# Entity-indicator matrix times transposed W, scaled by inverse row sums

A Trainium2 kernel in raw Bass, and a series of changes to it. Each change is traced through the code, then its result is given.

The kernel multiplies transposed `x_t` by `w_t` over 12500 entity rows: a head of 128 and 84 rows, then 12 blocks of 8 tiles of 128 rows, double-buffered in two slots of `x_sb` and `w_raw`. ScalarE and VectorE split each fp32 weight block into three bf16 parts in `w_parts`, and TensorE multiplies the top bf16 halves of x by those parts and a ones column into eight PSUM banks, so that column 384 holds the row sum. Meanwhile VectorE and ScalarE check that the low halves of x are zero, into columns of `low_max`; if one is not, an fp32 path recomputes the output. The last block arrives in four pieces of 256 users, whose banks ScalarE and VectorE add up and scale into `y`, which the sync stream stores. Semaphore counts order every hand-over between engines and DMAs.

## The reference

~~~python
import numpy as np
import jax
import jax.numpy as jnp
def _softmax(x, axis=-1):
    return jax.nn.softmax(x, axis=axis)
def _gelu(x):
    return jax.nn.gelu(x, approximate=True)
def _silu(x):
    return jax.nn.silu(x)
def _sigmoid(x):
    return jax.nn.sigmoid(x)
def _layernorm(x, axis=-1, eps=1e-05):
    m = jnp.mean(x, axis=axis, keepdims=True)
    v = jnp.var(x, axis=axis, keepdims=True)
    return (x - m) / jnp.sqrt(v + eps)
def _scatter_add(tgt, idx, src, axis=0):
    return tgt.at[idx].add(src)
def _segment_sum(src, seg, n):
    return jax.ops.segment_sum(src, seg, n)
kernel_name = 'mk_rec_standalone_d1_rec_r8_a2f685'
def setup_inputs(seed: int=0):
    np.random.seed(seed)
    _w = jnp.asarray
    def _rec_inputs():
        import jax
        import jax.numpy as jnp
        _rk = jax.random.key(seed)
        r_entity_idxs = jax.random.bernoulli(jax.random.fold_in(_rk, 1), 0.5, (1024, 12500)).astype(jnp.float32)
        return r_entity_idxs
    r_entity_idxs = _rec_inputs()
    def _L0_rec_setup():
        import jax, jax.numpy as jnp
        import numpy as np
        BATCH = 256
        N_ENTITIES = 12500
        LATENT = 128
        key = jax.random.key(seed)
        k1, k2 = jax.random.split(key)
        entity_idxs = jax.random.randint(k1, (BATCH, N_ENTITIES), 0, 2).astype(jnp.float32)
        W = jax.random.normal(k2, (LATENT, N_ENTITIES), dtype=jnp.float32) * (1.0 / np.sqrt(N_ENTITIES))
        return {'entity_idxs': entity_idxs, 'W': W}
    _L0_rec_all = _L0_rec_setup()
    _L0_rec_in = {k: v for k, v in _L0_rec_all.items() if k in ('W',)}
    del _L0_rec_all
    return {'r_entity_idxs': r_entity_idxs, 'L0_rec_W': _L0_rec_in['W']}
def reference(r_entity_idxs, L0_rec_W):
    import jax
    import jax.numpy as jnp
    def _L0_rec_ref(entity_idxs, W):
        import jax, jax.numpy as jnp
        import numpy as np
        BATCH = 256
        N_ENTITIES = 12500
        LATENT = 128
        entities = jnp.einsum('be,le->bl', entity_idxs, W)
        s = jnp.sum(entity_idxs, axis=1)
        s_safe = jnp.where(s != 0, s, 1.0)
        scale = jnp.where(s != 0, 1.0 / s_safe, 1.0)
        return entities * scale[:, None]
    y = _L0_rec_ref(r_entity_idxs, L0_rec_W)
    return y
_drawn_inputs = setup_inputs
def setup_inputs(seed=0):
    import zlib
    import numpy as np
    out = dict(_drawn_inputs(seed))
    spreads = {}
    factors = {}
    for name, (base, spread) in spreads.items():
        noise = np.random.default_rng([zlib.crc32(name.encode()), seed]).standard_normal(out[name].shape)
        drawn = base * np.exp(spread * noise) if base else spread * noise
        out[name] = jnp.asarray(drawn.astype(out[name].dtype))
    for name, factor in factors.items():
        out[name] = (out[name] * factor).astype(out[name].dtype)
    return out
~~~

## The kernel

This version passes the check below.

~~~python
from contextlib import ExitStack
import concourse.bass as bass
from concourse import mybir
F32 = mybir.dt.float32
BF16 = mybir.dt.bfloat16
U16 = mybir.dt.uint16
I32 = mybir.dt.int32
ALU = mybir.AluOpType
ACT = mybir.ActivationFunctionType
AX = mybir.AxisListType
P = 128
T = 8
CHUNK = 2
CHUNKS = T // CHUNK
SLOTS = 2
LOW, TOP = 0, 1
PARTS = 3
PIECE = 2
def rec_kernel(nc, x_t, w_t, out):
    E, B = x_t.shape
    L = w_t.shape[1]
    BANKS = B // P
    PIECES = BANKS // PIECE
    USERS = PIECE * P
    BLOCKS = E // (P * T)
    head_rows = E - BLOCKS * P * T
    head = [(r, min(P, head_rows - r)) for r in range(0, head_rows, P)]
    HEAD = len(head)
    ONES = PARTS * L
    N = ONES + 1
    LAST_COL = BLOCKS * CHUNKS
    CHECKS = LAST_COL + 2 * (PIECES - 1) + CHUNKS
    assert BLOCKS % 2 == 0 and BLOCKS >= 4 and HEAD == 2 and N < 512 and B % USERS == 0
    x_blocks = x_t[head_rows:E, :].rearrange("(n p j) b -> n p j b", p=P, j=T)
    w_blocks = w_t[head_rows:E, :].rearrange("(n p j) l -> n p j l", p=P, j=T)
    with ExitStack() as ctx:
        def sb(name, shape, dt):
            return ctx.enter_context(nc.sbuf_tensor(name, shape, dt))
        def sem(name):
            return ctx.enter_context(nc.semaphore(name))
        x_sb = sb("x_sb", [P, SLOTS, T, B], F32)
        w_raw = sb("w_raw", [P, SLOTS, T, L], F32)
        w_rest = sb("w_rest", [P, T, L], F32)
        w_parts = sb("w_parts", [P, SLOTS, T, N], BF16)
        low_max = sb("low_max", [P, CHECKS], F32)
        act_out = sb("act_out", [P, 2, CHUNK * B], BF16)
        any_low = sb("any_low", [P, 1], BF16)
        one = sb("one", [P, 1], BF16)
        inexact = sb("inexact", [1, 1], I32)
        row_sum = sb("row_sum", [P, BANKS, 3], F32)
        y_sum = sb("y_sum", [P, BANKS, L], F32)
        y = sb("y", [P, BANKS, L], F32)
        w_full = sb("w_full", [P, SLOTS, T, L + 1], F32)
        acc = ctx.enter_context(nc.psum_tensor("acc", [P, BANKS, 512], F32))
        x_top = x_sb[:, :, :, :].bitcast(BF16).rearrange("p s j (b h) -> p s j b h", h=2)[:, :, :, :, TOP]
        x_low = x_sb[:, :, :, :].bitcast(U16).rearrange("p s j (b h) -> p s j b h", h=2)[:, :, :, :, LOW]
        w_top = w_raw[:, :, :, :].bitcast(BF16).rearrange("p s j (l h) -> p s j l h", h=2)[:, :, :, :, TOP]
        rest_top = w_rest[:, :, :].bitcast(BF16).rearrange("p j (l h) -> p j l h", h=2)[:, :, :, TOP]
        def part(s, k, rows=P, tiles=slice(0, T)):
            return w_parts[0:rows, s, tiles, k * L:(k + 1) * L]
        WHOLE = [(P, slice(0, T))]
        SHORT = [(rows, slice(k, k + 1)) for k, (_, rows) in enumerate(head)]
        def chunk(c):
            return slice(c * CHUNK, (c + 1) * CHUNK)
        def users(q):
            return slice(q * USERS, (q + 1) * USERS)
        x_in = [[sem(f"x_in_{s}_{c}") for c in range(CHUNKS)] for s in range(SLOTS)]
        w_in = [sem(f"w_in_{s}") for s in range(SLOTS)]
        x_head_in = [sem(f"x_head_in_{k}") for k in range(HEAD)]
        w_head_in = sem("w_head_in")
        piece_in = [sem(f"piece_in_{q}") for q in range(PIECES - 1)]
        ones_set = sem("ones_set")
        hi_done = sem("hi_done")
        rest_done = sem("rest_done")
        mid_done = sem("mid_done")
        split_done = sem("split_done")
        products_done = sem("products_done")
        dve_checked = sem("dve_checked")
        act_checked = sem("act_checked")
        bank_full = sem("bank_full")
        lo_out = sem("lo_out")
        mid_added = sem("mid_added")
        sum_step = sem("sum_step")
        y_summed = sem("y_summed")
        y_ready = sem("y_ready")
        y_out = sem("y_out")
        low_known = sem("low_known")
        low_summed = sem("low_summed")
        path_known = sem("path_known")
        full_in = [sem(f"full_in_{s}") for s in range(SLOTS)]
        full_used = sem("full_used")
        full_bank = sem("full_bank")
        full_step = sem("full_step")
        full_inverse = sem("full_inverse")
        full_ready = sem("full_ready")
        full_out = sem("full_out")
        block = ctx.enter_context(nc.Block())
        @block.gpsimd
        def _(pool):
            nc.gpsimd.memset(w_parts[:, :, :, ONES:N], 1.0)
            nc.gpsimd.memset(w_full[:, :, :, L:L + 1], 1.0)
            nc.gpsimd.memset(one[:, :], 1.0)
            nc.gpsimd.memset(low_max[:, :], 0.0).then_inc(ones_set, 1)
        @block.sync
        def _(sp):
            def load_w(m, s):
                sp.dma_start(w_raw[:, s, :, :].rearrange("p j l -> p (j l)"),
                             w_blocks[m - 1].rearrange("p j l -> p (j l)")).then_inc(w_in[s], 16)
            def load_x(m, s, c):
                sp.dma_start(x_sb[:, s, chunk(c), :].rearrange("p j b -> p (j b)"),
                             x_blocks[m - 1, :, chunk(c), :].rearrange("p j b -> p (j b)")).then_inc(x_in[s][c], 16)
            def free_chunk(m, c):
                sp.wait_ge(products_done, m * CHUNKS + c + 1)
                sp.wait_ge(act_checked if c % 2 else dve_checked, m * CHUNKS + c + 1)
            for k, (row, rows) in enumerate(head):
                sp.dma_start(w_raw[0:rows, 0, k, :], w_t[row:row + rows, :]).then_inc(w_head_in, 16)
            for k, (row, rows) in enumerate(head):
                sp.dma_start(x_sb[0:rows, 0, k, :], x_t[row:row + rows, :]).then_inc(x_head_in[k], 16)
            load_w(1, 1)
            load_x(1, 1, 0)
            load_x(1, 1, 1)
            sp.wait_ge(split_done, 1)
            load_w(2, 0)
            load_x(1, 1, 2)
            load_x(1, 1, 3)
            with sp.Fori(1, BLOCKS // 2) as i:
                for s in range(SLOTS):
                    m = 2 * i + s
                    sp.wait_ge(split_done, m)
                    load_w(m + 1, 1 - s)
                    for c in range(CHUNKS):
                        free_chunk(m - SLOTS, c)
                        load_x(m, s, c)
            for c in range(CHUNKS):
                free_chunk(BLOCKS - SLOTS, c)
            for q in range(PIECES - 1):
                sp.dma_start(x_sb[:, 0, :, users(q)], x_blocks[BLOCKS - 1, :, :, users(q)]).then_inc(piece_in[q], 16)
            for c in range(CHUNKS):
                sp.dma_start(x_sb[:, 0, chunk(c), users(PIECES - 1)],
                             x_blocks[BLOCKS - 1, :, chunk(c), users(PIECES - 1)]).then_inc(x_in[0][c], 16)
            for q in range(PIECES):
                sp.wait_ge(y_ready, (q + 1) * PIECE)
                sp.dma_start(out[users(q), :].rearrange("(b p) l -> p b l", p=P),
                             y[:, q * PIECE:(q + 1) * PIECE, :]).then_inc(y_out, 16)
            sp.wait_ge(path_known, 1)
            with sp.If(sp.value_load(inexact[0:1, 0:1], min_val=0, max_val=1) != 0):
                def load_full(n, s):
                    sp.dma_start(w_full[:, s, :, 0:L], w_blocks[n]).then_inc(full_in[s], 16)
                    sp.dma_start(x_sb[:, s, :, :], x_blocks[n]).then_inc(full_in[s], 16)
                load_full(0, 0)
                load_full(1, 1)
                with sp.Fori(1, BLOCKS // 2) as i:
                    for s in range(SLOTS):
                        sp.wait_ge(full_used, 2 * i + s - 1)
                        load_full(2 * i + s, s)
                sp.wait_ge(full_used, BLOCKS - 1)
                for k, (row, rows) in enumerate(head):
                    sp.dma_start(w_full[0:rows, 0, k, 0:L], w_t[row:row + rows, :]).then_inc(full_in[0], 16)
                    sp.dma_start(x_sb[0:rows, 0, k, :], x_t[row:row + rows, :]).then_inc(full_in[0], 16)
                sp.wait_ge(y_out, 16 * PIECES)
                sp.wait_ge(full_ready, BANKS)
                sp.dma_start(out.rearrange("(b p) l -> p b l", p=P), y[:, :, :]).then_inc(full_out, 16)
                sp.wait_ge(full_out, 16)
            sp.wait_ge(y_out, 16 * PIECES)
        @block.scalar
        def _(act):
            def hi(s, shape=WHOLE):
                for rows, tiles in shape:
                    op = nc.scalar.activation(part(s, 0, rows, tiles), w_top[0:rows, s, tiles, :], ACT.Copy)
                op.then_inc(hi_done, 1)
            def mid(m, s, shape=WHOLE):
                act.wait_ge(rest_done, m + 1)
                for rows, tiles in shape:
                    op = nc.scalar.activation(part(s, 1, rows, tiles), rest_top[0:rows, tiles, :], ACT.Copy)
                op.then_inc(mid_done, 1)
            def low_sum(low, rows, buf, col, count):
                tiles, n = low.shape[1:]
                nc.scalar.activation(act_out[0:rows, buf, 0:tiles * n].rearrange("p (j b) -> p j b", j=tiles), low,
                                     ACT.Copy, accum_out=low_max[0:rows, bass.ds(col, 1)]).then_inc(act_checked, count)
            def check(m, s, c, landed):
                act.wait_ge(act_checked, m * CHUNKS + c - 3)
                act.wait_ge(x_in[s][c], landed)
                low_sum(x_low[:, s, chunk(c), :], P, c // 2, m * CHUNKS + c, 2)
            def step(m, s, x_landed, w_landed):
                act.wait_ge(w_in[1 - s], w_landed)
                act.wait_ge(products_done, m * CHUNKS)
                hi(1 - s)
                check(m, s, 1, x_landed)
                mid(m + 1, 1 - s)
                check(m, s, 3, x_landed)
            act.wait_ge(w_head_in, 16 * HEAD)
            hi(0, SHORT)
            mid(0, 0, SHORT)
            act.wait_ge(ones_set, 1)
            act.wait_ge(x_head_in[1], 16)
            low_sum(x_low[0:head[1][1], 0, 1:2, :], head[1][1], 0, 1, CHUNKS)
            act.wait_ge(w_in[1], 16)
            hi(1)
            mid(1, 1)
            with act.Fori(0, BLOCKS // 2 - 1) as i:
                step(2 * i + 1, 1, 16 * (i + 1), 16 * (i + 1))
                step(2 * i + 2, 0, 16 * (i + 1), 16 * (i + 2))
            step(BLOCKS - 1, 1, 16 * (BLOCKS // 2), 16 * (BLOCKS // 2))
            def lo_to_sbuf(b):
                act.wait_ge(bank_full, b + 1)
                nc.scalar.activation(y_sum[:, b, :], acc[:, b, 2 * L:3 * L], ACT.Copy).then_inc(lo_out, 1)
            def scale(b):
                act.wait_ge(y_summed, b + 1)
                nc.scalar.activation(y[:, b, :], y_sum[:, b, :], ACT.Copy,
                                     scale=row_sum[:, b, 2:3]).then_inc(y_ready, 1)
            for q in range(PIECES - 1):
                act.wait_ge(act_checked, LAST_COL - 2 + q)
                act.wait_ge(piece_in[q], 16)
                low_sum(x_low[:, 0, T // 2:T, users(q)], P, q % 2, LAST_COL + 2 * q + 1, 1)
                for b in range(q * PIECE, (q + 1) * PIECE):
                    lo_to_sbuf(b)
                    scale(b)
            for c in (1, 3):
                act.wait_ge(act_checked, LAST_COL + PIECES - 3 + c // 2)
                act.wait_ge(x_in[0][c], 16 * (BLOCKS // 2))
                low_sum(x_low[:, 0, chunk(c), users(PIECES - 1)], P, (PIECES - 1 + c // 2) % 2,
                        LAST_COL + 2 * (PIECES - 1) + c, 1)
            for b in range(BANKS - PIECE, BANKS):
                lo_to_sbuf(b)
            for b in range(BANKS - PIECE, BANKS):
                scale(b)
        @block.vector
        def _(dve):
            def rest(m, s, shape=WHOLE):
                dve.wait_ge(hi_done, m + 1)
                for rows, tiles in shape:
                    op = nc.vector.tensor_tensor(w_rest[0:rows, tiles, :], w_raw[0:rows, s, tiles, :],
                                                 part(s, 0, rows, tiles), ALU.subtract)
                op.then_inc(rest_done, 1)
            def lo(m, s, shape=WHOLE):
                dve.wait_ge(mid_done, m + 1)
                for rows, tiles in shape:
                    op = nc.vector.tensor_tensor(part(s, 2, rows, tiles), w_rest[0:rows, tiles, :],
                                                 part(s, 1, rows, tiles), ALU.subtract)
                op.then_inc(split_done, 1)
            def low_largest(low, rows, col, count):
                nc.vector.tensor_reduce(low_max[0:rows, bass.ds(col, 1)], low, AX.XY, ALU.max).then_inc(
                    dve_checked, count)
            def check(m, s, c, landed):
                dve.wait_ge(x_in[s][c], landed)
                low_largest(x_low[:, s, chunk(c), :], P, m * CHUNKS + c, 2)
            def step(m, s, x_landed):
                dve.wait_ge(split_done, m + 1)
                rest(m + 1, 1 - s)
                check(m, s, 0, x_landed)
                lo(m + 1, 1 - s)
                check(m, s, 2, x_landed)
            rest(0, 0, SHORT)
            lo(0, 0, SHORT)
            dve.wait_ge(ones_set, 1)
            dve.wait_ge(x_head_in[0], 16)
            low_largest(x_low[0:head[0][1], 0, 0:1, :], head[0][1], 0, CHUNKS)
            dve.wait_ge(split_done, 1)
            rest(1, 1)
            lo(1, 1)
            with dve.Fori(0, BLOCKS // 2 - 1) as i:
                step(2 * i + 1, 1, 16 * (i + 1))
                step(2 * i + 2, 0, 16 * (i + 1))
            step(BLOCKS - 1, 1, 16 * (BLOCKS // 2))
            def inverse_row_sum(b, s, stepped):
                nc.vector.tensor_scalar(row_sum[:, b, 0:1], s, 0.0, None, ALU.is_equal).then_inc(stepped, 1)
                dve.wait_ge(stepped, 2 * b + 1)
                nc.vector.tensor_tensor(row_sum[:, b, 1:2], s, row_sum[:, b, 0:1], ALU.add).then_inc(stepped, 1)
                dve.wait_ge(stepped, 2 * b + 2)
                return nc.vector.reciprocal(row_sum[:, b, 2:3], row_sum[:, b, 1:2])
            for q in range(PIECES):
                if q < PIECES - 1:
                    dve.wait_ge(piece_in[q], 16)
                    low_largest(x_low[:, 0, 0:T // 2, users(q)], P, LAST_COL + 2 * q, 1)
                else:
                    for c in (0, 2):
                        dve.wait_ge(x_in[0][c], 16 * (BLOCKS // 2))
                        low_largest(x_low[:, 0, chunk(c), users(q)], P, LAST_COL + 2 * q + c, 1)
                for b in range(q * PIECE, (q + 1) * PIECE):
                    dve.wait_ge(bank_full, b + 1)
                    dve.wait_ge(lo_out, b + 1)
                    nc.vector.tensor_tensor(y_sum[:, b, :], acc[:, b, L:2 * L], y_sum[:, b, :],
                                            ALU.add).then_inc(mid_added, 1)
                    inverse_row_sum(b, acc[:, b, ONES:N], sum_step)
                    dve.wait_ge(mid_added, b + 1)
                    nc.vector.tensor_tensor(y_sum[:, b, :], acc[:, b, 0:L], y_sum[:, b, :],
                                            ALU.add).then_inc(y_summed, 1)
            dve.wait_ge(act_checked, LAST_COL + PIECES + 1)
            dve.wait_ge(dve_checked, LAST_COL + PIECES + 1)
            nc.vector.tensor_reduce(any_low[:, :], low_max[:, :], AX.X, ALU.max).then_inc(low_known, 1)
            dve.wait_ge(low_summed, 1)
            nc.vector.tensor_scalar(inexact[0:1, 0:1], acc[0:1, 0, N:N + 1], 0.0, None,
                                    ALU.is_gt).then_inc(path_known, 1)
            dve.wait_ge(path_known, 1)
            with dve.If(dve.value_load(inexact[0:1, 0:1], min_val=0, max_val=1) != 0):
                dve.wait_ge(y_out, 16 * PIECES)
                for b in range(BANKS):
                    dve.wait_ge(full_bank, b + 1)
                    inverse_row_sum(b, acc[:, b, L:L + 1], full_step).then_inc(full_inverse, 1)
                    dve.wait_ge(full_inverse, b + 1)
                    nc.vector.tensor_scalar(y[:, b, :], acc[:, b, 0:L], row_sum[:, b, 2:3], None,
                                            ALU.mult).then_inc(full_ready, 1)
        @block.tensor
        def _(pe):
            def product(s, j, rows, b, first=False, last=False):
                return nc.tensor.matmul(acc[:, b, 0:N], x_top[0:rows, s, j, b * P:(b + 1) * P],
                                        w_parts[0:rows, s, j, :], start=first, stop=last)
            def step(m, s, x_landed):
                pe.wait_ge(split_done, m + 1)
                for c in range(CHUNKS):
                    pe.wait_ge(x_in[s][c], x_landed)
                    for j in range(c * CHUNK, (c + 1) * CHUNK):
                        for b in range(BANKS):
                            mm = product(s, j, P, b)
                    mm.then_inc(products_done, 1)
            pe.wait_ge(ones_set, 1)
            pe.wait_ge(split_done, 1)
            for k, (row, rows) in enumerate(head):
                pe.wait_ge(x_head_in[k], 16)
                for b in range(BANKS):
                    mm = product(0, k, rows, b, first=k == 0)
            mm.then_inc(products_done, CHUNKS)
            with pe.Fori(0, BLOCKS // 2 - 1) as i:
                step(2 * i + 1, 1, 16 * (i + 1))
                step(2 * i + 2, 0, 16 * (i + 1))
            step(BLOCKS - 1, 1, 16 * (BLOCKS // 2))
            pe.wait_ge(split_done, BLOCKS + 1)
            for q in range(PIECES - 1):
                pe.wait_ge(piece_in[q], 16)
                for b in range(q * PIECE, (q + 1) * PIECE):
                    for j in range(T):
                        mm = product(0, j, P, b, last=j == T - 1)
                    mm.then_inc(bank_full, 1)
            for c in range(CHUNKS):
                pe.wait_ge(x_in[0][c], 16 * (BLOCKS // 2))
                for b in range(BANKS - PIECE, BANKS):
                    for j in range(c * CHUNK, (c + 1) * CHUNK):
                        mm = product(0, j, P, b, last=j == T - 1)
                    if c == CHUNKS - 1:
                        mm.then_inc(bank_full, 1)
            pe.wait_ge(low_known, 1)
            nc.tensor.matmul(acc[0:1, 0, N:N + 1], any_low[:, :], one[:, :], start=True,
                             stop=True).then_inc(low_summed, 1)
            pe.wait_ge(path_known, 1)
            with pe.If(pe.value_load(inexact[0:1, 0:1], min_val=0, max_val=1) != 0):
                def product_full(s, j, rows, b, first, last):
                    return nc.tensor.matmul(acc[:, b, 0:L + 1], x_sb[0:rows, s, j, b * P:(b + 1) * P],
                                            w_full[0:rows, s, j, :], start=first, stop=last)
                def multiply_full(s, landed, first):
                    pe.wait_ge(full_in[s], landed)
                    for j in range(T):
                        for b in range(BANKS):
                            mm = product_full(s, j, P, b, first and j == 0, False)
                    mm.then_inc(full_used, 1)
                multiply_full(0, 32, True)
                multiply_full(1, 32, False)
                with pe.Fori(1, BLOCKS // 2) as i:
                    for s in range(SLOTS):
                        multiply_full(s, 32 * i + 32, False)
                pe.wait_ge(full_in[0], 32 * (BLOCKS // 2) + 32 * HEAD)
                for b in range(BANKS):
                    for k, (row, rows) in enumerate(head):
                        mm = product_full(0, k, rows, b, False, k == HEAD - 1)
                    mm.then_inc(full_bank, 1)
def kernel(r_entity_idxs, L0_rec_W):
    import numpy as np
    import concourse.bacc as bacc
    from concourse.bass_utils import run_bass_kernel_spmd
    nc = bacc.Bacc("TRN2", target_bir_lowering=False, num_devices=1)
    arrays = {"x_t": np.ascontiguousarray(np.asarray(r_entity_idxs).T),
              "w_t": np.ascontiguousarray(np.asarray(L0_rec_W).T)}
    x_t = nc.dram_tensor("x_t", arrays["x_t"].shape, F32, kind="ExternalInput").ap()
    w_t = nc.dram_tensor("w_t", arrays["w_t"].shape, F32, kind="ExternalInput").ap()
    out = nc.dram_tensor("out", (x_t.shape[1], w_t.shape[1]), F32, kind="ExternalOutput").ap()
    rec_kernel(nc, x_t, w_t, out)
    result = run_bass_kernel_spmd(nc, [arrays], core_ids=[0])
    return result.results[0]["out"]
~~~

## The check

Each version is built for the chip and then run in the instruction-level simulator with its race detector on. The run must end, and the outputs must be finite and agree with the reference within bounds. A version can fail by a data race (a PSUM bank conflict among them), a semaphore race, a deadlock, NaN or inf, wrong values, a read of memory that it has not written, or a refusal by the build. The simulator fills memory that was never written with NaN and refuses most reads of bytes that still belong to an earlier tile.

## Change 1, to the kernel above

~~~diff
--- before.py
+++ after.py
@@ -56,10 +56,8 @@
         x_low = x_sb[:, :, :, :].bitcast(U16).rearrange("p s j (b h) -> p s j b h", h=2)[:, :, :, :, LOW]
         w_top = w_raw[:, :, :, :].bitcast(BF16).rearrange("p s j (l h) -> p s j l h", h=2)[:, :, :, :, TOP]
         rest_top = w_rest[:, :, :].bitcast(BF16).rearrange("p j (l h) -> p j l h", h=2)[:, :, :, TOP]
-        def part(s, k, rows=P, tiles=slice(0, T)):
-            return w_parts[0:rows, s, tiles, k * L:(k + 1) * L]
-        WHOLE = [(P, slice(0, T))]
-        SHORT = [(rows, slice(k, k + 1)) for k, (_, rows) in enumerate(head)]
+        def part(s, tiles, k):
+            return w_parts[:, s, 0:tiles, k * L:(k + 1) * L]
         def chunk(c):
             return slice(c * CHUNK, (c + 1) * CHUNK)
         def users(q):
@@ -164,15 +162,11 @@
             sp.wait_ge(y_out, 16 * PIECES)
         @block.scalar
         def _(act):
-            def hi(s, shape=WHOLE):
-                for rows, tiles in shape:
-                    op = nc.scalar.activation(part(s, 0, rows, tiles), w_top[0:rows, s, tiles, :], ACT.Copy)
-                op.then_inc(hi_done, 1)
-            def mid(m, s, shape=WHOLE):
+            def hi(tiles, s):
+                nc.scalar.activation(part(s, tiles, 0), w_top[:, s, 0:tiles, :], ACT.Copy).then_inc(hi_done, 1)
+            def mid(tiles, m, s):
                 act.wait_ge(rest_done, m + 1)
-                for rows, tiles in shape:
-                    op = nc.scalar.activation(part(s, 1, rows, tiles), rest_top[0:rows, tiles, :], ACT.Copy)
-                op.then_inc(mid_done, 1)
+                nc.scalar.activation(part(s, tiles, 1), rest_top[:, 0:tiles, :], ACT.Copy).then_inc(mid_done, 1)
             def low_sum(low, rows, buf, col, count):
                 tiles, n = low.shape[1:]
                 nc.scalar.activation(act_out[0:rows, buf, 0:tiles * n].rearrange("p (j b) -> p j b", j=tiles), low,
@@ -184,19 +178,19 @@
             def step(m, s, x_landed, w_landed):
                 act.wait_ge(w_in[1 - s], w_landed)
                 act.wait_ge(products_done, m * CHUNKS)
-                hi(1 - s)
+                hi(T, 1 - s)
                 check(m, s, 1, x_landed)
-                mid(m + 1, 1 - s)
+                mid(T, m + 1, 1 - s)
                 check(m, s, 3, x_landed)
             act.wait_ge(w_head_in, 16 * HEAD)
-            hi(0, SHORT)
-            mid(0, 0, SHORT)
+            hi(HEAD, 0)
+            mid(HEAD, 0, 0)
             act.wait_ge(ones_set, 1)
             act.wait_ge(x_head_in[1], 16)
             low_sum(x_low[0:head[1][1], 0, 1:2, :], head[1][1], 0, 1, CHUNKS)
             act.wait_ge(w_in[1], 16)
-            hi(1)
-            mid(1, 1)
+            hi(T, 1)
+            mid(T, 1, 1)
             with act.Fori(0, BLOCKS // 2 - 1) as i:
                 step(2 * i + 1, 1, 16 * (i + 1), 16 * (i + 1))
                 step(2 * i + 2, 0, 16 * (i + 1), 16 * (i + 2))
@@ -226,18 +220,14 @@
                 scale(b)
         @block.vector
         def _(dve):
-            def rest(m, s, shape=WHOLE):
+            def rest(tiles, m, s):
                 dve.wait_ge(hi_done, m + 1)
-                for rows, tiles in shape:
-                    op = nc.vector.tensor_tensor(w_rest[0:rows, tiles, :], w_raw[0:rows, s, tiles, :],
-                                                 part(s, 0, rows, tiles), ALU.subtract)
-                op.then_inc(rest_done, 1)
-            def lo(m, s, shape=WHOLE):
+                nc.vector.tensor_tensor(w_rest[:, 0:tiles, :], w_raw[:, s, 0:tiles, :], part(s, tiles, 0),
+                                        ALU.subtract).then_inc(rest_done, 1)
+            def lo(tiles, m, s):
                 dve.wait_ge(mid_done, m + 1)
-                for rows, tiles in shape:
-                    op = nc.vector.tensor_tensor(part(s, 2, rows, tiles), w_rest[0:rows, tiles, :],
-                                                 part(s, 1, rows, tiles), ALU.subtract)
-                op.then_inc(split_done, 1)
+                nc.vector.tensor_tensor(part(s, tiles, 2), w_rest[:, 0:tiles, :], part(s, tiles, 1),
+                                        ALU.subtract).then_inc(split_done, 1)
             def low_largest(low, rows, col, count):
                 nc.vector.tensor_reduce(low_max[0:rows, bass.ds(col, 1)], low, AX.XY, ALU.max).then_inc(
                     dve_checked, count)
@@ -246,18 +236,18 @@
                 low_largest(x_low[:, s, chunk(c), :], P, m * CHUNKS + c, 2)
             def step(m, s, x_landed):
                 dve.wait_ge(split_done, m + 1)
-                rest(m + 1, 1 - s)
+                rest(T, m + 1, 1 - s)
                 check(m, s, 0, x_landed)
-                lo(m + 1, 1 - s)
+                lo(T, m + 1, 1 - s)
                 check(m, s, 2, x_landed)
-            rest(0, 0, SHORT)
-            lo(0, 0, SHORT)
+            rest(HEAD, 0, 0)
+            lo(HEAD, 0, 0)
             dve.wait_ge(ones_set, 1)
             dve.wait_ge(x_head_in[0], 16)
             low_largest(x_low[0:head[0][1], 0, 0:1, :], head[0][1], 0, CHUNKS)
             dve.wait_ge(split_done, 1)
-            rest(1, 1)
-            lo(1, 1)
+            rest(T, 1, 1)
+            lo(T, 1, 1)
             with dve.Fori(0, BLOCKS // 2 - 1) as i:
                 step(2 * i + 1, 1, 16 * (i + 1))
                 step(2 * i + 2, 0, 16 * (i + 1))
~~~

The per-row-group head split, with its `WHOLE` and `SHORT` shapes, is replaced by single instructions in `hi`, `mid`, `rest` and `lo` that cover all 128 partitions of a given tile count. Two things are to be checked: whether every element of `w_raw` that `hi(HEAD, 0)` and `rest(HEAD, 0, 0)` read has been written, and whether the head calls of `product` read only rows of `w_parts` that hold loaded weights.

`head` is `[(0, 128), (128, 84)]`, because 12 blocks of 1024 rows leave 212 of the 12500. The sync stream fills `w_raw[0:128, 0, 0, :]` and `w_raw[0:84, 0, 1, :]`, and `act.wait_ge(w_head_in, 16 * HEAD)` covers both loads. The next write to slot 0 is `load_w(2, 0)`, behind `sp.wait_ge(split_done, 1)`; that count comes from `lo(HEAD, 0, 0)`, which depends on `hi(HEAD, 0)`. Now `hi(HEAD, 0)` reads `w_top[:, s, 0:tiles, :]` with `tiles` equal to 2, so all 128 partitions of tile 1. Partitions 84 to 127, 44 rows of 128 floats, have no writer before that read. `rest(HEAD, 0, 0)` reads the same 44 rows later.

The head calls of `product` slice `w_parts[0:rows, s, j, :]`, with `rows` 84 for tile 1, so no sum takes an unloaded row. A chip would not be harmed: the stray values stay in rows that these matmuls skip. The simulator's rule is broken all the same, since `hi(HEAD, 0)` reads bytes of `w_raw` that nothing has written.

Verdict: it reads memory that it has not written, or goes out of bounds.

Result: the version read memory that it had not written, or went out of bounds.

~~~text
RuntimeError: Attempt to read data for sbuf tensor w_raw (id: 7) accessed memory that's partially uninitialized
~~~

## Change 2, to the kernel above

~~~diff
--- before.py
+++ after.py
@@ -208,22 +208,25 @@
                 act.wait_ge(y_summed, b + 1)
                 nc.scalar.activation(y[:, b, :], y_sum[:, b, :], ACT.Copy,
                                      scale=row_sum[:, b, 2:3]).then_inc(y_ready, 1)
+            def check_last(k, low, col):
+                act.wait_ge(act_checked, LAST_COL - 2 + k)
+                low_sum(low, P, k % 2, col, 1)
             for q in range(PIECES - 1):
-                act.wait_ge(act_checked, LAST_COL - 2 + q)
                 act.wait_ge(piece_in[q], 16)
-                low_sum(x_low[:, 0, T // 2:T, users(q)], P, q % 2, LAST_COL + 2 * q + 1, 1)
+                check_last(q, x_low[:, 0, T // 2:T, users(q)], LAST_COL + 2 * q + 1)
+                if q:
+                    scale((q - 1) * PIECE)
                 for b in range(q * PIECE, (q + 1) * PIECE):
                     lo_to_sbuf(b)
-                    scale(b)
-            for c in (1, 3):
-                act.wait_ge(act_checked, LAST_COL + PIECES - 3 + c // 2)
-                act.wait_ge(x_in[0][c], 16 * (BLOCKS // 2))
-                low_sum(x_low[:, 0, chunk(c), users(PIECES - 1)], P, (PIECES - 1 + c // 2) % 2,
-                        LAST_COL + 2 * (PIECES - 1) + c, 1)
-            for b in range(BANKS - PIECE, BANKS):
+            q = PIECES - 1
+            act.wait_ge(x_in[0][1], 16 * (BLOCKS // 2))
+            check_last(q, x_low[:, 0, chunk(1), users(q)], LAST_COL + 2 * q + 1)
+            scale((q - 1) * PIECE)
+            for b in range(q * PIECE, (q + 1) * PIECE):
                 lo_to_sbuf(b)
-            for b in range(BANKS - PIECE, BANKS):
-                scale(b)
+            scale(q * PIECE)
+            act.wait_ge(x_in[0][3], 16 * (BLOCKS // 2))
+            check_last(q + 1, x_low[:, 0, chunk(3), users(q)], LAST_COL + 2 * q + 3)
         @block.vector
         def _(dve):
             def rest(m, s, shape=WHOLE):
~~~

The scalar stream's tail now runs its checks through `check_last`, calls `scale` once per piece on bank `q * PIECE`, delayed behind later work, and moves its last check to the end. Two things are to be checked: whether all banks of `y` are written and `y_ready` reaches each count the sync stream awaits, and whether each reuse of an `act_out` buffer is ordered by the `act_checked` wait.

`BANKS` is 8, `PIECE` is 2 and `PIECES` is 4. The tail calls `scale(0)` at `q` 1, `scale(2)` at `q` 2, then `scale((q - 1) * PIECE)` and `scale(q * PIECE)` with `q` 3, which are banks 4 and 6. No other line outside the `If` blocks writes `y`, so banks 1, 3, 5 and 7 stay unwritten and `y_ready` ends at 4. The sync stream's first wait, `sp.wait_ge(y_ready, (q + 1) * PIECE)`, asks for 2, which `scale(0)` and `scale(2)` supply. The store then reads `y[:, 0:2, :]`, and bank 1 holds nothing. A second fault lies behind it: the third wait asks for 6, which never comes. The store of piece 0 is met first.

`check_last(2)` reuses `act_out` buffer 0 after waiting for 48, a count reached before `check_last(0)` adds its 49th. `scale(0)` between them waits on `y_summed`, which needs `lo_out` from `lo_to_sbuf(0)`, queued behind `check_last(0)` on ScalarE's FIFO. No line reads `act_out`; the break is the read of `y`.

Verdict: it reads memory that it has not written, or goes out of bounds.

Result: the version read memory that it had not written, or went out of bounds.

~~~text
RuntimeError: Attempt to read data for sbuf tensor y (id: 17) accessed memory that's partially uninitialized
~~~

## Change 3, to the kernel above

~~~diff
--- before.py
+++ after.py
@@ -112,10 +112,13 @@
             def free_chunk(m, c):
                 sp.wait_ge(products_done, m * CHUNKS + c + 1)
                 sp.wait_ge(act_checked if c % 2 else dve_checked, m * CHUNKS + c + 1)
+            def load_x_head(k):
+                row, rows = head[k]
+                sp.dma_start(x_sb[0:rows, 0, k, :], x_t[row:row + rows, :]).then_inc(x_head_in[k], 16)
+            load_x_head(0)
             for k, (row, rows) in enumerate(head):
                 sp.dma_start(w_raw[0:rows, 0, k, :], w_t[row:row + rows, :]).then_inc(w_head_in, 16)
-            for k, (row, rows) in enumerate(head):
-                sp.dma_start(x_sb[0:rows, 0, k, :], x_t[row:row + rows, :]).then_inc(x_head_in[k], 16)
+            load_x_head(1)
             load_w(1, 1)
             load_x(1, 1, 0)
             load_x(1, 1, 1)
~~~

The sync stream now issues the first head load of `x_sb` before the head loads of `w_raw`, and the second one after them, through a helper `load_x_head`. Two things are to be checked: whether each reader of head data waits on the full count of its own `x_head_in[k]` or `w_head_in`, and whether later loads into slot 0 of `x_sb` and `w_raw` stay behind the head's readers.

`load_x_head(k)` increments `x_head_in[k]` by 16, and each of those semaphores has one DMA. VectorE's head check and TensorE's first tile wait for 16 on `x_head_in[0]`; ScalarE's head check and TensorE's second tile wait for 16 on `x_head_in[1]`. Both weight loads share `w_head_in`, and `hi(0, SHORT)` waits for 32, their full sum; `rest(0, 0, SHORT)` follows through `hi_done`. No reader relies on the order in which the four loads are issued.

The next write to `w_raw` slot 0, `load_w(2, 0)`, waits for `split_done` 1, which needs `mid_done`, then `rest_done`, so both head readers have finished. The next write to `x_sb` slot 0 is block 2's chunk 0, tiles 0 and 1. `free_chunk(0, 0)` waits for `products_done` and `dve_checked`, which first rise when the last head matmul and VectorE's check finish. ScalarE's check of tile 1 is covered by `sp.wait_ge(split_done, m)` with `m` 2: that needs `mid(1, 1)`, queued behind the check on ScalarE, whose queue is strict FIFO by the Trainium skill's page "PSUM — Partial Sum Buffer".

Verdict: it passes the check.

Result: the version passed the check.

## Change 4, on top of change 3

~~~diff
--- before.py
+++ after.py
@@ -91,7 +91,6 @@
         full_used = sem("full_used")
         full_bank = sem("full_bank")
         full_step = sem("full_step")
-        full_inverse = sem("full_inverse")
         full_ready = sem("full_ready")
         full_out = sem("full_out")
         block = ctx.enter_context(nc.Block())
@@ -265,29 +264,46 @@
                 step(2 * i + 1, 1, 16 * (i + 1))
                 step(2 * i + 2, 0, 16 * (i + 1))
             step(BLOCKS - 1, 1, 16 * (BLOCKS // 2))
-            def inverse_row_sum(b, s, stepped):
-                nc.vector.tensor_scalar(row_sum[:, b, 0:1], s, 0.0, None, ALU.is_equal).then_inc(stepped, 1)
-                dve.wait_ge(stepped, 2 * b + 1)
-                nc.vector.tensor_tensor(row_sum[:, b, 1:2], s, row_sum[:, b, 0:1], ALU.add).then_inc(stepped, 1)
-                dve.wait_ge(stepped, 2 * b + 2)
-                return nc.vector.reciprocal(row_sum[:, b, 2:3], row_sum[:, b, 1:2])
+            def row_sum_is_zero(q, col):
+                banks = slice(q * PIECE, (q + 1) * PIECE)
+                return nc.vector.tensor_scalar(row_sum[:, banks, 0], acc[:, banks, col], 0.0, None, ALU.is_equal)
+            def safe_row_sum(q, col):
+                banks = slice(q * PIECE, (q + 1) * PIECE)
+                return nc.vector.tensor_tensor(row_sum[:, banks, 1], acc[:, banks, col], row_sum[:, banks, 0], ALU.add)
+            def inverse_row_sum(q):
+                banks = slice(q * PIECE, (q + 1) * PIECE)
+                return nc.vector.reciprocal(row_sum[:, banks, 2], row_sum[:, banks, 1])
+            def add_part(b, k):
+                return nc.vector.tensor_tensor(y_sum[:, b, :], acc[:, b, k * L:(k + 1) * L], y_sum[:, b, :], ALU.add)
+            def finish(q):
+                b, c = q * PIECE, q * PIECE + 1
+                dve.wait_ge(bank_full, (q + 1) * PIECE)
+                dve.wait_ge(lo_out, (q + 1) * PIECE)
+                row_sum_is_zero(q, ONES).then_inc(sum_step, 1)
+                add_part(b, 1).then_inc(mid_added, 1)
+                dve.wait_ge(sum_step, 3 * q + 1)
+                safe_row_sum(q, ONES).then_inc(sum_step, 1)
+                add_part(c, 1).then_inc(mid_added, 1)
+                dve.wait_ge(sum_step, 3 * q + 2)
+                inverse_row_sum(q).then_inc(sum_step, 1)
+                dve.wait_ge(mid_added, b + 1)
+                add_part(b, 0).then_inc(y_summed, 1)
+                dve.wait_ge(mid_added, c + 1)
+                add_part(c, 0).then_inc(y_summed, 1)
+                dve.wait_ge(sum_step, 3 * q + 3)
+                dve.wait_ge(y_summed, c + 1)
+                nc.vector.tensor_scalar(y[:, c, :], y_sum[:, c, :], row_sum[:, c, 2:3], None,
+                                        ALU.mult).then_inc(y_ready, 1)
             for q in range(PIECES):
                 if q < PIECES - 1:
                     dve.wait_ge(piece_in[q], 16)
                     low_largest(x_low[:, 0, 0:T // 2, users(q)], P, LAST_COL + 2 * q, 1)
                 else:
-                    for c in (0, 2):
-                        dve.wait_ge(x_in[0][c], 16 * (BLOCKS // 2))
-                        low_largest(x_low[:, 0, chunk(c), users(q)], P, LAST_COL + 2 * q + c, 1)
-                for b in range(q * PIECE, (q + 1) * PIECE):
-                    dve.wait_ge(bank_full, b + 1)
-                    dve.wait_ge(lo_out, b + 1)
-                    nc.vector.tensor_tensor(y_sum[:, b, :], acc[:, b, L:2 * L], y_sum[:, b, :],
-                                            ALU.add).then_inc(mid_added, 1)
-                    inverse_row_sum(b, acc[:, b, ONES:N], sum_step)
-                    dve.wait_ge(mid_added, b + 1)
-                    nc.vector.tensor_tensor(y_sum[:, b, :], acc[:, b, 0:L], y_sum[:, b, :],
-                                            ALU.add).then_inc(y_summed, 1)
+                    dve.wait_ge(x_in[0][0], 16 * (BLOCKS // 2))
+                    low_largest(x_low[:, 0, chunk(0), users(q)], P, LAST_COL + 2 * q, 1)
+                finish(q)
+            dve.wait_ge(x_in[0][2], 16 * (BLOCKS // 2))
+            low_largest(x_low[:, 0, chunk(2), users(q)], P, LAST_COL + 2 * q + 2, 1)
             dve.wait_ge(act_checked, LAST_COL + PIECES + 1)
             dve.wait_ge(dve_checked, LAST_COL + PIECES + 1)
             nc.vector.tensor_reduce(any_low[:, :], low_max[:, :], AX.X, ALU.max).then_inc(low_known, 1)
@@ -297,12 +313,17 @@
             dve.wait_ge(path_known, 1)
             with dve.If(dve.value_load(inexact[0:1, 0:1], min_val=0, max_val=1) != 0):
                 dve.wait_ge(y_out, 16 * PIECES)
-                for b in range(BANKS):
-                    dve.wait_ge(full_bank, b + 1)
-                    inverse_row_sum(b, acc[:, b, L:L + 1], full_step).then_inc(full_inverse, 1)
-                    dve.wait_ge(full_inverse, b + 1)
-                    nc.vector.tensor_scalar(y[:, b, :], acc[:, b, 0:L], row_sum[:, b, 2:3], None,
-                                            ALU.mult).then_inc(full_ready, 1)
+                for q in range(PIECES):
+                    dve.wait_ge(full_bank, (q + 1) * PIECE)
+                    row_sum_is_zero(q, L).then_inc(full_step, 1)
+                    dve.wait_ge(full_step, 3 * q + 1)
+                    safe_row_sum(q, L).then_inc(full_step, 1)
+                    dve.wait_ge(full_step, 3 * q + 2)
+                    inverse_row_sum(q).then_inc(full_step, 1)
+                    dve.wait_ge(full_step, 3 * q + 3)
+                    for b in range(q * PIECE, (q + 1) * PIECE):
+                        nc.vector.tensor_scalar(y[:, b, :], acc[:, b, 0:L], row_sum[:, b, 2:3], None,
+                                                ALU.mult).then_inc(full_ready, 1)
         @block.tensor
         def _(pe):
             def product(s, j, rows, b, first=False, last=False):
~~~

The vector stream now computes inverse row sums per piece, in `finish(q)` and on the full path, scales bank `c` there itself, and moves its last low-half check after the final `finish`. Two things are to be checked: whether each bank of `y` is scaled by one engine with `y_ready` counting it once, and whether `lo_out` can reach `(q + 1) * PIECE` given the scalar stream's waits on `y_summed`.

The scalar stream still calls `scale(b)` for all eight banks, each writing `y[:, b, :]` and adding 1 to `y_ready`. The new `finish(q)` also writes `y[:, c, :]` for `c` equal to 1, 3, 5 and 7 and adds 1 each time. Odd banks thus have two writers with no wait between them, and `y_ready` would count 12 for 8 banks. This fault is not met first, because no scaling on either engine is ever reached.

In piece 0 TensorE brings `bank_full` to 2. ScalarE runs `lo_to_sbuf(0)`, so `lo_out` is 1, then `scale(0)` waits in `act.wait_ge(y_summed, b + 1)` for 1. `lo_to_sbuf(1)`, the only source of `lo_out` 2, stands behind that wait in the same stream. VectorE's `finish(0)` passes its `bank_full` wait and stops at `dve.wait_ge(lo_out, (q + 1) * PIECE)`, asking for 2, before any `add_part`. The first `y_summed` increment comes after it. ScalarE needs `y_summed` 1 at `lo_out` 1; VectorE needs `lo_out` 2 at `y_summed` 0. Neither moves, and the sync stream stays at `y_ready` 2 with the count at 0.

Verdict: it deadlocks.

Result: the version deadlocked.

~~~text
DeadlockException: Deadlock detected!
simulate(): machine quiescent with 17 timeline(s) still parked — deadlock:
  core 0 I-1280: parked on SemWait { wait: SyncWait { sync_type: semaphore, id: 96, ant_name: Some("barrier_Pool_Activation_PE_DVE_SP_gather"), wait_mode: sem_ge_imm, wait_value: Some(4), wait_reg: None }, receive_overhead_ns: 8 }
  core 0 I-196: parked on SemWait { wait: SyncWait { sync_type: semaphore, id: 129, ant_name: Some("y_ready"), wait_mode: sem_ge_imm, wait_value: Some(2), wait_reg: None }, receive_overhead_ns: 0 }
  core 0 I-385: parked on SemWait { wait: SyncWait { sync_type: semaphore, id: 128, ant_name: Some("y_summed"), wait_mode: sem_ge_imm, wait_value: Some(1), wait_reg: None }, receive_overhead_ns: 8 }
[cut]
~~~
